# A change to a kernel

A Trainium2 kernel in raw Bass. Each change is traced through the code before it is run; then its result is given, and at the end why.

## The inputs

The reference program's inputs, by name, type and shape:

~~~text
x: float32 [4, 1024, 1024]
ctx_512: float32 [4, 1024, 256]
L0_xattn_W_k: float32 [256, 256]
L0_xattn_b_k: float32 [256]
L0_xattn_ln_gamma: float32 [1024]
L0_xattn_ln_beta: float32 [1024]
L0_ffn_gate_w: float32 [1024, 8]
L0_ffn_w1: float32 [8, 1024, 3584]
L0_ffn_w2: float32 [8, 3584, 1024]
L0_ffn_w3: float32 [8, 1024, 3584]
~~~

## The kernel

This version passes the check below. Parts that the changes do not touch are left out, as marked.

~~~python
import concourse.bass as bass
from concourse import mybir
from contextlib import ExitStack
F32 = mybir.dt.float32
F32R = mybir.dt.float32r
I32 = mybir.dt.int32
U32 = mybir.dt.uint32
ALU = mybir.AluOpType
ACT = mybir.ActivationFunctionType
AX = mybir.AxisListType
P = 128
BATCH, SEQ, D = 4, 1024, 1024
CD = 256
E, M = 8, 3584
T = BATCH * SEQ
KT = D // P
MT = M // P
BANK = 512
UNIT = 4
UNITS = SEQ // (UNIT * P)
BT = SEQ // P
LIST = T
NOROW = T
SB = 3
PADROW = E * LIST
TAB = E * LIST + 4 * P
SLOTS = (2 * T // P + E + 2 * E) // SB
META = 32
assert SLOTS < META
LN_EPS, SIM_EPS = 1e-5, 1e-6
SIM_SCALE = 1024 ** -0.5
class Chain:
    def __init__(self, eng, sem, base, per_pass):
        self.eng, self.sem, self.base, self.n, self.per_pass = eng, sem, base, 0, per_pass
    def __call__(self, ins):
        self.n += 1
        ins.then_inc(self.sem, 1)
        self.eng.wait_ge(self.sem, self.base + self.n)
    def close(self):
        assert self.n == self.per_pass, (self.n, self.per_pass)
def attend_and_route(nc, x, ctx_in, W_k, b_k, gamma, beta, gate_w, x1_out, x2_rows, table, meta):
    RING_PRE = 2
    RING_B = 12 + UNITS * 18
    with ExitStack() as st:
        def sb(name, shape, dt=F32):
            return st.enter_context(nc.sbuf_tensor(name, shape, dt))
        def sem(name):
            return st.enter_context(nc.semaphore(name))
        xin = sb("xin", [P, UNITS, UNIT, D])
        ctxt = sb("ctxt", [P, BT, CD])
        wk_in = sb("wk_in", [P, 2, CD])
        wkT = sb("wkT", [P, 2, CD])
        bk_row = sb("bk_row", [1, CD])
        ones_row = sb("ones_row", [1, BANK])
        gam = sb("gam", [P, D])
        bet = sb("bet", [P, D])
# ... lines 57 to 59 left out
        before = sb("before", [P, P])
        ctxT = sb("ctxT", [P, 2, SEQ])
        kvT = sb("kvT", [P, 2, SEQ])
        kv = sb("kv", [P, BT, CD])
        pn = sb("pn", [P, 2, D])
        pT = sb("pT", [P, KT, UNIT * P])
        oT = sb("oT", [P, 2, UNIT * P])
        z = sb("z", [P, 2, D])
        x1 = sb("x1", [P, 2, D])
        x2 = sb("x2", [P, 2, D])
        x2T = sb("x2T", [P, 2, KT, P])
        st_a = sb("st_a", [P, UNIT, 2, 6])
        mv_a = sb("mv_a", [P, UNIT, 2])
        rs_a = sb("rs_a", [P, UNIT])
        st_s = sb("st_s", [P, 2, 2, 6])
        mv_s = sb("mv_s", [P, 2, 2])
        rs_s = sb("rs_s", [P, 2])
        st_b = sb("st_b", [P, 2, 2, 6])
        mv_b = sb("mv_b", [P, 2, 2])
        rs_b = sb("rs_b", [P, 2])
# ... lines 80 to 86 left out
        lg = sb("lg", [P, BT, E])
        pr = sb("pr", [P, BT, E])
        t0 = sb("t0", [P, BT, E])
        oh1 = sb("oh1", [P, BT, E])
        oh2 = sb("oh2", [P, BT, E])
        both = sb("both", [P, BT, E])
        m1 = sb("m1", [P, BT])
        m2 = sb("m2", [P, BT])
        mk = sb("mk", [P, BT])
        msum = sb("msum", [P, BT])
        posf = sb("posf", [P, 2, BT])
        posi = sb("posi", [P, 2, BT], I32)
        rec = sb("rec", [P, 2, BT, 2], I32)
        rowid = sb("rowid", [P, BT], I32)
        pref = sb("pref", [P, E], I32)
        preff = sb("preff", [P, E])
        eidf = sb("eidf", [P, E])
        ebase = sb("ebase", [P, E])
        lbase = sb("lbase", [P, E])
        empty = sb("empty", [P, TAB // P, 2], I32)
        zrow = sb("zrow", [1, D])
        c8 = sb("c8", [P, 12, E])
        i8 = sb("i8", [P, 2, E], I32)
        sidx = sb("sidx", [1, META, E], I32)
        sl = sb("sl", [1, 8, META, E])
        metaf = sb("metaf", [1, 4, META])
        ring = st.enter_context(nc.psum_tensor("ring", [P, 2, BANK], F32))
        simp = st.enter_context(nc.psum_tensor("simp", [P, 2, D], F32))
        rout = st.enter_context(nc.psum_tensor("rout", [P, BANK], F32))
        lgp = rout[:, 0:BT * E].rearrange("p (t e) -> p t e", e=E)
        rkp = rout[:, BT * E:2 * BT * E].rearrange("p (t e) -> p t e", e=E)
        totp = rout[:, 2 * BT * E:2 * BT * E + E]
        s_const = sem("s_const")
        s_pool = sem("s_pool")
        s_mask = sem("s_mask")
        s_init = sem("s_init")
        s_ctx = sem("s_ctx")
        s_xin = [sem(f"s_xin{i}") for i in range(UNITS)]
        s_ring = sem("s_ring")
        s_ev = sem("s_ev")
# ... lines 127 to 132 left out
        s_z1 = sem("s_z1")
        s_nmx = sem("s_nmx")
        s_exp = sem("s_exp")
        s_x1 = sem("s_x1")
        s_mvb = sem("s_mvb")
        s_rsb = sem("s_rsb")
        s_x2 = sem("s_x2")
        s_st = [sem(f"s_st{i}") for i in range(2)]
        s_lg = sem("s_lg")
        s_lgr = sem("s_lgr")
        s_pe = sem("s_pe")
        s_both = sem("s_both")
        s_rk = sem("s_rk")
        s_rec = sem("s_rec")
        s_scat = sem("s_scat")
        s_dv = sem("s_dv")
        s_pq = sem("s_pq")
        xr = x.rearrange("b (t p) d -> (b t) p d", p=P)
        outr = x1_out.rearrange("b (t p) d -> (b t) p d", p=P)
        x2r = x2_rows[0:T, :].rearrange("(t p) d -> t p d", p=P)
        block = st.enter_context(nc.Block())
        @block.sync
        def _(sp):
            sp.dma_start(wk_in[:, :, :], W_k.rearrange("(a p) c -> p a c", p=P)).then_inc(s_const, 16)
            sp.dma_start(bk_row[:, :], b_k.rearrange("(a n) -> a n", a=1)).then_inc(s_const, 16)
            sp.dma_start(gam[:, :], gamma.partition_broadcast(P)).then_inc(s_const, 16)
            sp.dma_start(bet[:, :], beta.partition_broadcast(P)).then_inc(s_const, 16)
            sp.dma_start(gw[:, :, :], gate_w.rearrange("(k p) e -> p k e", p=P)).then_inc(s_const, 16)
            with sp.Fori(0, BATCH) as b:
                sp.wait_ge(s_ev, b * RING_B)
                sp.dma_start(ctxt[:, :, :],
                             ctx_in[bass.ds(b, 1)].rearrange("b (t p) c -> p (b t) c", p=P)).then_inc(s_ctx, 16)
                for u in range(UNITS):
                    sp.wait_ge(s_x1, b * BT)
                    sp.dma_start(xin[:, u, :, :], xr[bass.ds(b * BT + u * UNIT, UNIT)].rearrange(
                        "t p d -> p t d")).then_inc(s_xin[u], 16)
                for t in range(BT):
                    sp.wait_ge(s_x1, b * BT + t + 1)
                    sp.dma_start(outr[bass.ds(b * BT + t, 1)].rearrange("t p d -> (t p) d"),
                                 x1[:, t % 2, :]).then_inc(s_st[t % 2], 16)
                    sp.wait_ge(s_x2, b * BT + t + 1)
                    sp.dma_start(x2r[bass.ds(b * BT + t, 1)].rearrange("t p d -> (t p) d"),
                                 x2[:, t % 2, :]).then_inc(s_st[t % 2], 16)
            for i in range(2):
                sp.wait_ge(s_st[i], BATCH * BT // 2 * 32)
        @block.gpsimd
        def _(pool):
            step = Chain(pool, s_pool, 0, 13)
            nc.gpsimd.memset(leps[:, :], LN_EPS).then_inc(s_mask, 1)
            nc.gpsimd.memset(seps[:, :], SIM_EPS / SIM_SCALE ** 2).then_inc(s_mask, 1)
            nc.gpsimd.memset(onesm[:, :], 1.0).then_inc(s_mask, 1)
            nc.gpsimd.memset(zrow[:, :], 0.0).then_inc(s_mask, 1)
            nc.gpsimd.memset(ones_row[:, :], 1.0).then_inc(s_mask, 1)
            nc.gpsimd.memset(mhalf[:, :], -0.5).then_inc(s_mask, 1)
            step(nc.gpsimd.memset(ident[:, :], 1.0))
            step(nc.gpsimd.affine_select(out=ident[:, :], in_=ident[:, :], compare_op=ALU.is_equal, fill=0.0,
                                         base=0, pattern=[[1, P]], channel_multiplier=-1))
            step(nc.gpsimd.memset(before[:, :], 1.0))
            step(nc.gpsimd.affine_select(out=before[:, :], in_=before[:, :], compare_op=ALU.is_gt, fill=0.0,
                                         base=0, pattern=[[1, P]], channel_multiplier=-1))
            step(nc.gpsimd.iota(pref[:, :], [[-1, E]], base=E, channel_multiplier=0))
            step(nc.gpsimd.tensor_copy(preff[:, :], pref[:, :]))
            step(nc.gpsimd.tensor_scalar(eidf[:, :], preff[:, :], -1.0, float(E), ALU.mult, ALU.add))
            step(nc.gpsimd.tensor_scalar(ebase[:, :], eidf[:, :], float(LIST), None, ALU.mult))
            step(nc.gpsimd.tensor_copy(lbase[:, :], ebase[:, :]))
            step(nc.gpsimd.iota(rowid[:, :], [[P, BT]], base=0, channel_multiplier=1))
            step(nc.gpsimd.iota(sidx[:, :, :], [[1, META], [0, E]], base=0, channel_multiplier=0))
            step(nc.gpsimd.iota(empty[:, :, 0:1], [[0, TAB // P], [0, 1]], base=NOROW, channel_multiplier=0))
            step(nc.gpsimd.iota(empty[:, :, 1:2], [[0, TAB // P], [0, 1]], base=0, channel_multiplier=0))
            step.close()
            pool.dma_start(table.rearrange("(p n) c -> p (n c)", p=P),
                           empty[:, :, :].rearrange("p n c -> p (n c)")).then_inc(s_init, 16)
            pool.wait_ge(s_mask, 6)
            pool.dma_start(x2_rows[T:T + 1, :], zrow[:, :]).then_inc(s_init, 16)
            pool.wait_ge(s_init, 32)
            with pool.Fori(0, BATCH) as b:
                step = Chain(pool, s_pq, b * (UNITS * (1 + UNIT * 2)), UNITS * (1 + UNIT * 2))
                def sim_rstd(t):
                    pool.wait_ge(s_mvs, b * BT + t + 1)
                    step(nc.gpsimd.tensor_tensor(ve[:, 4 + t % 2:5 + t % 2], mv_s[:, t % 2, 1:2], seps[:, :],
                                                 ALU.add))
                    nc.gpsimd.tensor_tensor(rs_s[:, t % 2:t % 2 + 1], ve[:, 4 + t % 2:5 + t % 2], mhalf[:, 0:1],
                                            ALU.pow).then_inc(s_rss, 1)
                def row_rstd(t):
                    pool.wait_ge(s_mvb, b * BT + t + 1)
                    step(nc.gpsimd.tensor_tensor(ve[:, 8 + t % 2:9 + t % 2], mv_b[:, t % 2, 1:2], leps[:, 0:1],
                                                 ALU.add))
                    nc.gpsimd.tensor_tensor(rs_b[:, t % 2:t % 2 + 1], ve[:, 8 + t % 2:9 + t % 2], mhalf[:, 0:1],
                                            ALU.pow).then_inc(s_rsb, 1)
                for u in range(UNITS):
                    pool.wait_ge(s_mva, b * UNITS + u + 1)
                    step(nc.gpsimd.tensor_tensor(ve[:, 0:UNIT], mv_a[:, :, 1], leps[:, :], ALU.add))
                    nc.gpsimd.tensor_tensor(rs_a[:, :], ve[:, 0:UNIT], mhalf[:, :], ALU.pow).then_inc(s_rsa, 1)
                    for what, t in SCHEDULE:
                        if what == "stats":
                            sim_rstd(u * UNIT + t)
                        elif what == "x1":
                            row_rstd(u * UNIT + t)
                step.close()
                pool.wait_ge(s_rec, b + 1)
                pool.wait_ge(s_init, 32)
                for c in range(2):
                    for t in range(BT):
                        pool.indirect_dma_start(
                            out=table, out_offset=bass.IndirectOffsetOnAxis(ap=posi[:, c, t:t + 1], axis=0),
                            in_=rec[:, c, t, :], in_offset=None).then_inc(s_scat, 16)
            pool.wait_ge(s_scat, BATCH * 2 * BT * 16)
        @block.tensor
        def _(pe):
            pe.wait_ge(s_pool, 2)
            pe.wait_ge(s_mask, 6)
            pe.wait_ge(s_const, 80)
            for dc in range(2):
                for c in range(2):
                    mm = pe.transpose(ring[:, dc, c * P:(c + 1) * P], wk_in[:, dc, c * P:(c + 1) * P], ident[:, :])
                mm.then_inc(s_ring, 1)
            with pe.Fori(0, BATCH) as b:
# ... lines 250 to 260 left out
                for dc in range(2):
                    for jh in range(2):
                        pe.wait_ge(s_ev, g0 + max(n - 1, 4))
                        o = ring[:, n % 2, :]
                        for c in range(2):
                            pe.matmul(o, wkT[:, c, dc * P:(dc + 1) * P], ctxT[:, c, jh * BANK:(jh + 1) * BANK],
                                      start=(c == 0), stop=False)
                        pe.matmul(o, bk_row[:, dc * P:(dc + 1) * P], ones_row[:, :], start=False,
                                  stop=True).then_inc(s_ring, 1)
                        n += 1
                for q in range(BT // 2):
# ... lines 272 to 279 left out
                    n += 1
                for u in range(UNITS):
                    for t in range(UNIT):
                        pe.wait_ge(s_pn, b * BT + u * UNIT + t + 1)
# ... lines 284 to 300 left out
                    def sim(t):
                        pe.wait_ge(s_z1, b * BT + t - 1 if t >= 2 else b * BT)
                        for h in range(2):
                            for dc in range(2):
                                mm = pe.matmul(simp[:, t % 2, h * BANK:(h + 1) * BANK],
                                               oT[:, dc, (t % UNIT) * P:(t % UNIT + 1) * P],
                                               kvT[:, dc, h * BANK:(h + 1) * BANK], start=(dc == 0), stop=(dc == 1))
                        mm.then_inc(s_sim, 1)
                    sim(u * UNIT)
# ... lines 310 to 339 left out
        def _(act):
            def put(out, in_):
                nc.scalar.activation(out, in_, ACT.Copy).then_inc(s_ev, 1)
            for dc in range(2):
                act.wait_ge(s_ring, dc + 1)
                put(wkT[:, :, dc * P:(dc + 1) * P], ring[:, dc, 0:2 * P].rearrange("p (c j) -> p c j", c=2))
            with act.Fori(0, BATCH) as b:
                g0 = b * RING_B + RING_PRE
                n = 0
                for c in range(2):
                    for jh in range(2):
                        act.wait_ge(s_ring, g0 + n + 1)
                        put(ctxT[:, c, jh * BANK:(jh + 1) * BANK], ring[:, n % 2, :])
                        n += 1
                for dc in range(2):
                    for jh in range(2):
                        act.wait_ge(s_ring, g0 + n + 1)
                        put(kvT[:, dc, jh * BANK:(jh + 1) * BANK], ring[:, n % 2, :])
                        n += 1
                for q in range(BT // 2):
                    act.wait_ge(s_ring, g0 + n + 1)
                    put(kv[:, 2 * q:2 * q + 2, :], ring[:, n % 2, :].rearrange("p (h c) -> p h c", h=2))
                    n += 1
                for u in range(UNITS):
                    for t in range(UNIT):
                        for h in range(2):
                            act.wait_ge(s_ring, g0 + n + 1)
                            put(pT[:, 4 * h:4 * h + 4, t * P:(t + 1) * P],
                                ring[:, n % 2, :].rearrange("p (k i) -> p k i", k=4))
                            n += 1
                    for dc in range(2):
                        act.wait_ge(s_ring, g0 + n + 1)
                        put(oT[:, dc, :], ring[:, n % 2, :])
                        n += 1
                    for what, t in SCHEDULE:
                        t += u * UNIT
                        if what == "scores":
                            act.wait_ge(s_nmx, b * BT + t + 1)
                            nc.scalar.activation(z[:, t % 2, :], z[:, t % 2, :], ACT.Exp, bias=nmx[:, t % 2:t % 2 + 1],
                                                 accum_out=esum[:, t % 2:t % 2 + 1]).then_inc(s_exp, 1)
                        elif what == "x2":
                            for h in range(2):
                                act.wait_ge(s_ring, g0 + n + 1)
                                put(x2T[:, t % 2, 4 * h:4 * h + 4, :],
                                    ring[:, n % 2, :].rearrange("p (k i) -> p k i", k=4))
                                n += 1
                act.wait_ge(s_lgr, b + 1)
                nc.scalar.activation(pr[:, :, :], lg[:, :, :], ACT.Exp).then_inc(s_pe, 1)
        @block.vector
        def _(dve):
            V = nc.vector
            def loaded():
                dve.wait_ge(s_const, 80)
            dve.wait_ge(s_pool, 13)
            dve.wait_ge(s_const, 80)
            with dve.Fori(0, BATCH) as b:
                step = Chain(dve, s_dv, b * DV_STEPS, DV_STEPS)
                def stats(t):
                    dve.wait_ge(s_sim, b * BT + t + 1)
                    V.bn_stats(st_s[:, t % 2, 0, :], simp[:, t % 2, 0:BANK])
                    step(V.bn_stats(st_s[:, t % 2, 1, :], simp[:, t % 2, BANK:D]))
                    loaded()
                    V.bn_aggr(mv_s[:, t % 2, :], st_s[:, t % 2, :, :].rearrange("p a s -> p (a s)")
                              ).then_inc(s_mvs, 1)
                def scores(t):
                    dve.wait_ge(s_mvs, b * BT + t + 1)
                    zt = z[:, t % 2, :]
                    V.scalar_tensor_tensor(out=zt, in0=simp[:, t % 2, :], scalar=mv_s[:, t % 2, 0:1], in1=gam[:, :],
                                           op0=ALU.subtract, op1=ALU.mult).then_inc(s_z1, 1)
                    dve.wait_ge(s_rss, b * BT + t + 1)
                    dve.wait_ge(s_z1, b * BT + t + 1)
                    step(V.scalar_tensor_tensor(out=zt, in0=zt, scalar=rs_s[:, t % 2:t % 2 + 1], in1=bet[:, :],
                                                op0=ALU.mult, op1=ALU.add))
                    V.tensor_reduce(nmx[:, t % 2:t % 2 + 1], zt, AX.X, ALU.max, negate=True).then_inc(s_nmx, 1)
                def x1_tile(u, t):
                    g = u * UNIT + t
                    dve.wait_ge(s_exp, b * BT + g + 1)
                    step(V.reciprocal(rsum[:, g % 2:g % 2 + 1], esum[:, g % 2:g % 2 + 1]))
                    if g >= 2:
                        dve.wait_ge(s_st[g % 2], b * (BT // 2 * 32) + 32 * (g // 2))
                    else:
                        dve.wait_ge(s_st[g % 2], b * (BT // 2 * 32))
                    V.scalar_tensor_tensor(out=x1[:, g % 2, :], in0=z[:, g % 2, :], scalar=rsum[:, g % 2:g % 2 + 1],
                                           in1=xin[:, u, t, :], op0=ALU.mult, op1=ALU.add).then_inc(s_x1, 1)
                    dve.wait_ge(s_x1, b * BT + g + 1)
                    V.bn_stats(st_b[:, g % 2, 0, :], x1[:, g % 2, 0:BANK])
                    step(V.bn_stats(st_b[:, g % 2, 1, :], x1[:, g % 2, BANK:D]))
                    loaded()
                    V.bn_aggr(mv_b[:, g % 2, :], st_b[:, g % 2, :, :].rearrange("p a s -> p (a s)")
                              ).then_inc(s_mvb, 1)
                def x2_tile(g):
                    dve.wait_ge(s_mvb, b * BT + g + 1)
                    dve.wait_ge(s_rsb, b * BT + g + 1)
                    dve.wait_ge(s_lg, b * BT + max(g - 1, 0))
                    V.tensor_scalar(x2[:, g % 2, :], x1[:, g % 2, :], mv_b[:, g % 2, 0:1], rs_b[:, g % 2:g % 2 + 1],
                                    ALU.subtract, ALU.mult).then_inc(s_x2, 1)
                for u in range(UNITS):
                    dve.wait_ge(s_xin[u], b * 16 + 16)
                    for t in range(UNIT):
                        V.bn_stats(st_a[:, t, 0, :], xin[:, u, t, 0:BANK])
                        last = V.bn_stats(st_a[:, t, 1, :], xin[:, u, t, BANK:D])
                    step(last)
                    loaded()
                    for t in range(UNIT):
                        last = V.bn_aggr(mv_a[:, t, :], st_a[:, t, :, :].rearrange("p a s -> p (a s)"))
                    last.then_inc(s_mva, 1)
                    dve.wait_ge(s_mva, b * UNITS + u + 1)
                    dve.wait_ge(s_rsa, b * UNITS + u + 1)
                    for t in range(UNIT):
                        g = 12 + u * 18 + 2 * t - 4 + RING_PRE
                        if t >= 2:
                            dve.wait_ge(s_ring, b * RING_B + g + 2)
                        elif u == 1:
                            dve.wait_ge(s_ring, b * RING_B + 12 + 8 + RING_PRE)
                        else:
                            dve.wait_ge(s_ring, b * RING_B)
                        V.tensor_scalar(pn[:, t % 2, :], xin[:, u, t, :], mv_a[:, t, 0:1], rs_a[:, t:t + 1],
                                        ALU.subtract, ALU.mult).then_inc(s_pn, 1)
                    for what, t in SCHEDULE:
                        if what == "stats":
                            stats(u * UNIT + t)
                        elif what == "scores":
                            scores(u * UNIT + t)
                        elif what == "x1":
                            x1_tile(u, t)
                        else:
                            x2_tile(u * UNIT + t)
                def wide(a):
                    return a.unsqueeze(2).to_broadcast([P, BT, E])
                def pref_b():
                    return preff[:, :].unsqueeze(1).to_broadcast([P, BT, E])
# ... lines 471 to 473 left out
                dve.wait_ge(s_pe, b + 1)
                step(V.tensor_reduce(msum[:, :], pr[:, :, :], AX.X, ALU.add))
                step(V.reciprocal(m2[:, :], msum[:, :]))
                step(V.tensor_tensor(pr[:, :, :], pr[:, :, :], wide(m2[:, :]), ALU.mult))
                def choose(top, onehot):
                    step(V.tensor_reduce(top, pr[:, :, :], AX.X, ALU.max))
                    step(V.tensor_tensor(t0[:, :, :], pr[:, :, :], wide(top), ALU.is_equal))
                    step(V.tensor_tensor(t0[:, :, :], t0[:, :, :], pref_b(), ALU.mult))
                    step(V.tensor_reduce(mk[:, :], t0[:, :, :], AX.X, ALU.max))
                    step(V.tensor_tensor(onehot, t0[:, :, :], wide(mk[:, :]), ALU.is_equal))
                choose(m1[:, :], oh1[:, :, :])
                step(V.scalar_tensor_tensor(out=pr[:, :, :], in0=oh1[:, :, :], scalar=-2.0, in1=pr[:, :, :],
                                            op0=ALU.mult, op1=ALU.add))
                choose(m2[:, :], oh2[:, :, :])
                V.tensor_tensor(both[:, :, :], oh1[:, :, :], oh2[:, :, :], ALU.add).then_inc(s_both, 1)
                step(V.tensor_tensor(msum[:, :], m1[:, :], m2[:, :], ALU.add))
                step(V.reciprocal(mk[:, :], msum[:, :]))
                dve.wait_ge(s_scat, b * (2 * BT * 16))
                for c, top in enumerate((m1, m2)):
                    V.tensor_tensor(rec[:, c, :, 1].bitcast(F32), top[:, :], mk[:, :], ALU.mult)
                    step(V.tensor_copy(rec[:, c, :, 0], rowid[:, :]))
                dve.wait_ge(s_rk, b + 1)
                step(V.tensor_tensor(t0[:, :, :], rkp, lbase[:, :].unsqueeze(1).to_broadcast([P, BT, E]), ALU.add))
                for c, oh in enumerate((oh1, oh2)):
                    step(V.tensor_tensor(oh[:, :, :], oh[:, :, :], t0[:, :, :], ALU.mult))
                    step(V.tensor_reduce(posf[:, c, :], oh[:, :, :], AX.X, ALU.add))
                step(V.tensor_tensor(lbase[:, :], lbase[:, :], totp, ALU.add))
                step(V.tensor_scalar(rowid[:, :], rowid[:, :], float(SEQ), None, ALU.add))
                V.tensor_copy(posi[:, :, :], posf[:, :, :]).then_inc(s_rec, 1)
                step.close()
            step = Chain(dve, s_dv, BATCH * DV_STEPS, 38)
            cnt, has, blk, nsl, two, end, beg, th = (c8[:, i, :] for i in range(8))
            tmp, tm2 = c8[:, 8, :], c8[:, 9, :]
            step(V.tensor_tensor(cnt, lbase[:, :], ebase[:, :], ALU.subtract))
            step(V.tensor_scalar(has, cnt, 1.0, None, ALU.min))
            step(V.tensor_scalar(i8[:, 0, :], cnt, float(P - 1), None, ALU.add))
            step(V.tensor_scalar(i8[:, 1, :], i8[:, 0, :], 7, None, ALU.logical_shift_right))
            step(V.tensor_copy(tmp, i8[:, 1, :]))
            step(V.tensor_scalar(tmp, tmp, 2.0, None, ALU.max))
            step(V.tensor_tensor(blk, tmp, has, ALU.mult))
            step(V.tensor_scalar(i8[:, 0, :], blk, 2.0, 86.0, ALU.add, ALU.mult))
            step(V.tensor_scalar(i8[:, 1, :], i8[:, 0, :], 8, None, ALU.logical_shift_right))
            step(V.tensor_copy(nsl, i8[:, 1, :]))
            step(V.scalar_tensor_tensor(out=two, in0=nsl, scalar=3.0, in1=blk, op0=ALU.mult, op1=ALU.subtract))
            step(V.tensor_tensor(th, nsl, two, ALU.subtract))
            step(V.tensor_copy(tmp, nsl))
            step(V.tensor_copy(tm2[:, 0:1], tmp[:, 0:1]))
            step(V.tensor_tensor(tm2[:, 1:E], tmp[:, 1:E], tmp[:, 0:E - 1], ALU.add))
            step(V.tensor_copy(tmp[:, 0:2], tm2[:, 0:2]))
            step(V.tensor_tensor(tmp[:, 2:E], tm2[:, 2:E], tm2[:, 0:E - 2], ALU.add))
            step(V.tensor_copy(end[:, 0:4], tmp[:, 0:4]))
            step(V.tensor_tensor(end[:, 4:E], tmp[:, 4:E], tmp[:, 0:E - 4], ALU.add))
            step(V.tensor_tensor(beg, end, nsl, ALU.subtract))
            def by_slot(a):
                return a[0:1, :].unsqueeze(1).to_broadcast([1, META, E])
# ... lines 529 to 534 left out
            step(V.tensor_tensor(over, i_in, by_slot(th), ALU.subtract))
            step(V.tensor_scalar(t_a, over, 0.0, float(-P), ALU.max, ALU.mult))
            step(V.scalar_tensor_tensor(out=t_a, in0=i_in, scalar=float(SB * P), in1=t_a, op0=ALU.mult, op1=ALU.add))
            step(V.tensor_tensor(t_a, t_a, by_slot(ebase[:, :]), ALU.add))
            step(V.tensor_tensor(t_a, t_a, mine, ALU.mult))
            step(V.tensor_reduce(metaf[:, 1, :], t_a, AX.X, ALU.add))
            step(V.tensor_scalar(t_b, over, 0.0, None, ALU.is_ge))
            step(V.tensor_scalar(t_b, t_b, -1.0, float(SB), ALU.mult, ALU.add))
            step(V.tensor_tensor(t_b, t_b, mine, ALU.mult))
            step(V.tensor_reduce(metaf[:, 3, :], t_b, AX.X, ALU.add))
            step(V.tensor_tensor(t_a, mine, by_slot(eidf[:, :]), ALU.mult))
            step(V.tensor_reduce(metaf[:, 0, :], t_a, AX.X, ALU.add))
            is3, pl = sl[:, 6, :, 0], sl[:, 7, :, 0]
            V.tensor_scalar(is3, metaf[:, 3, :], float(SB), None, ALU.is_equal)
            step(V.tensor_scalar(pl, metaf[:, 1, :], float(2 * P - PADROW), None, ALU.add))
            V.tensor_tensor(pl, pl, is3, ALU.mult).then_inc(s_dv, 1)
            dve.wait_ge(s_dv, BATCH * DV_STEPS + 39)
            V.tensor_scalar(metaf[:, 2, :], pl, float(PADROW), None, ALU.add).then_inc(s_dv, 1)
            dve.wait_ge(s_dv, BATCH * DV_STEPS + 40)
            V.tensor_copy(meta[:, :, :], metaf[:, :, :]).then_inc(s_dv, 1)
            step.close()
SCHEDULE = [("stats", 0), ("stats", 1), ("scores", 0), ("scores", 1), ("x1", 0), ("stats", 2), ("x2", 0),
            ("scores", 2), ("x1", 1), ("stats", 3), ("x2", 1), ("scores", 3), ("x1", 2), ("x2", 2), ("x1", 3),
            ("x2", 3)]
DV_STEPS = UNITS * (1 + UNIT * 4) + 1 + 3 + 5 + 1 + 5 + 2 + 2 + 1 + 4 + 2
def experts(nc, w1, w3, w2, out, x2_rows, table, meta):
    STEP4 = MT // 4 - 1
    with ExitStack() as st:
        def sb(name, shape, dt=F32):
            return st.enter_context(nc.sbuf_tensor(name, shape, dt))
        def sem(name):
            return st.enter_context(nc.semaphore(name))
        raw13 = [sb(f"raw13_{i}", [P, 2, KT, 2 * P]) for i in range(2)]
        raw2 = [sb(f"raw2_{i}", [P, 2, D]) for i in range(2)]
        hi13 = [sb(f"hi13_{i}", [P, 2, KT, P], F32R) for i in range(2)]
        lo13 = [sb(f"lo13_{i}", [P, 2, KT, P], F32R) for i in range(2)]
        hi2 = [sb(f"hi2_{i}", [P, D], F32R) for i in range(2)]
        lo2 = [sb(f"lo2_{i}", [P, D], F32R) for i in range(2)]
        xg = sb("xg", [P, SB, D])
        xhi = sb("xhi", [P, KT, SB * P], F32R)
        xlo = sb("xlo", [P, KT, SB * P], F32R)
        sil = sb("sil", [P, SB * P])
        hid = sb("hid", [P, SB * P])
        hhi = [sb(f"hhi_{i}", [P, SB * P], F32R) for i in range(2)]
        hlo = [sb(f"hlo_{i}", [P, SB * P], F32R) for i in range(2)]
        y = sb("y", [P, SB, D])
        id_g = sb("id_g", [P, SB, 2], I32)
        id_s = sb("id_s", [P, SB, 2], I32)
        ident = sb("ident2", [P, P])
        p1 = st.enter_context(nc.psum_tensor("p1", [P, BANK], F32))
        p3 = st.enter_context(nc.psum_tensor("p3", [P, BANK], F32))
        acc = st.enter_context(nc.psum_tensor("acc", [P, SB, D], F32))
        s_raw13 = [sem(f"s_raw13_{i}") for i in range(2)]
        s_raw2 = [sem(f"s_raw2_{i}") for i in range(2)]
        s_hi13 = sem("s_hi13")
        s_lo13 = sem("s_lo13")
        s_hi2 = sem("s_hi2")
        s_lo2 = sem("s_lo2")
        s_h1 = sem("s_h1")
        s_h3 = sem("s_h3")
        s_sil = sem("s_sil")
        s_hid = sem("s_hid")
        s_hhi = sem("s_hhi")
        s_hlo = sem("s_hlo")
        s_out = sem("s_out")
        s_t = sem("s_t")
        s_thi = sem("s_thi")
        s_tlo = sem("s_tlo")
        s_ya = sem("s_ya")
        s_yd = sem("s_yd")
        s_idg = sem("s_idg")
        s_ids = sem("s_ids")
        s_xg = sem("s_xg")
        s_sc = sem("s_sc")
        s_id = sem("s_id")
        out_rows = out.rearrange("b s d -> (b s) d")
        w1v = w1.rearrange("e (k p) m -> e p k m", p=P)
        w3v = w3.rearrange("e (k p) m -> e p k m", p=P)
        w2v = w2.rearrange("e (m p) d -> e p m d", p=P)
        block = st.enter_context(nc.Block())
        def slot_value(eng, row, s, most):
            return eng.value_load(meta[0:1, row, bass.ds(s, 1)], min_val=0, max_val=most)
        @block.sync
        def _(sp):
            def load(e, pair, parity, s):
                if not (isinstance(pair, int) and pair == 0 and isinstance(s, int)):
                    sp.wait_ge(s_lo13, s * MT + pair * 2 - 2)
                sp.dma_start(raw13[parity][:, 0], w1v[bass.ds(e, 1), :, :, bass.ds(pair * 2 * P, 2 * P)].rearrange(
                    "e p k m -> (e p) k m")).then_inc(s_raw13[parity], 16)
                sp.dma_start(raw13[parity][:, 1], w3v[bass.ds(e, 1), :, :, bass.ds(pair * 2 * P, 2 * P)].rearrange(
                    "e p k m -> (e p) k m")).then_inc(s_raw13[parity], 16)
                if not (isinstance(pair, int) and pair == 0 and isinstance(s, int)):
                    sp.wait_ge(s_lo2, s * MT + pair * 2 - 2)
                sp.dma_start(raw2[parity][:, :, :], w2v[bass.ds(e, 1), :, bass.ds(pair * 2, 2), :].rearrange(
                    "e p m d -> (e p) m d")).then_inc(s_raw2[parity], 16)
            e0 = slot_value(sp, 0, 0, E - 1)
            load(e0, 0, 0, 0)
            with sp.Fori(0, SLOTS) as s:
                nb = slot_value(sp, 3, s, SB)
                with sp.If(nb >= 2):
                    e = slot_value(sp, 0, s, E - 1)
                    with sp.Fori(0, MT // 4 - 1) as i:
                        load(e, i * 2 + 1, 1, s)
                        load(e, i * 2 + 2, 0, s)
                    load(e, MT // 2 - 1, 1, s)
                nxt = slot_value(sp, 3, s + 1, SB)
                with sp.If(nxt >= 2):
                    e = slot_value(sp, 0, s + 1, E - 1)
                    load(e, 0, 0, s + 1)
        @block.scalar
        def _(act):
            def split13(s, fills, par4):
                j, half = par4 // 2, par4 % 2
                act.wait_ge(s_raw13[j], (s * (MT // 4) + fills) * 32)
                nc.scalar.activation(hi13[par4 % 2][:, :, :, :].rearrange("p a k c -> p (a k) c"),
                                     raw13[j][:, :, :, half * P:(half + 1) * P].rearrange("p a k c -> p (a k) c"),
                                     ACT.Copy).then_inc(s_hi13, 1)
            def tile(s, base, q, quad, last):
                g = s * MT + base
                if not last:
                    act.wait_ge(s_h3, g + q)
                    split13(s, quad + (1 if q == 3 else 0), (q + 1) % 4)
                act.wait_ge(s_h1, g + q + 1)
                act.wait_ge(s_hid, g + q)
                nc.scalar.activation(sil[:, :], p1[:, 0:SB * P], ACT.Silu).then_inc(s_sil, 1)
                act.wait_ge(s_raw2[q // 2], (s * (MT // 4) + quad) * 16)
                nc.scalar.activation(hi2[q % 2][:, :], raw2[q // 2][:, q % 2, :], ACT.Copy).then_inc(s_hi2, 1)
                act.wait_ge(s_hid, g + q + 1)
                nc.scalar.activation(hhi[q % 2][:, :], hid[:, :], ACT.Copy).then_inc(s_hhi, 1)
            def rows_split(n):
                for q in range(2 * SB):
                    blk, k = q // 2, 4 * (q % 2)
                    act.wait_ge(s_t, n * (2 * SB) + q + 1)
                    nc.scalar.activation(xhi[:, k:k + 4, blk * P:(blk + 1) * P],
                                         (p1, p3)[q % 2][:, :].rearrange("p (k i) -> p k i", k=4),
                                         ACT.Copy).then_inc(s_thi, 1)
            rows_split(0)
            split13(0, 1, 0)
            with act.Fori(0, SLOTS) as s:
                nb = slot_value(act, 3, s, SB)
                nxt = slot_value(act, 3, s + 1, SB)
                with act.If(nb >= 2):
                    with act.Fori(0, STEP4) as i:
                        for q in range(4):
                            tile(s, i * 4, q, i + 1, False)
                    for q in range(4):
                        tile(s, STEP4 * 4, q, STEP4 + 1, q == 3)
                    rows_split(s + 1)
                with act.If(nxt >= 2):
                    split13(s + 1, 1, 0)
                with act.If(nb >= 2):
                    act.wait_ge(s_ids, s * 32 + 32)
                    act.wait_ge(s_out, s + 1)
                    act.wait_ge(s_sc, s * (SB * 16))
                    for j in range(SB):
                        last = nc.scalar.activation(y[:, j, 0:BANK], acc[:, j, 0:BANK], ACT.Copy,
                                                    scale=id_s[:, j, 1:2].bitcast(F32))
                    last.then_inc(s_ya, 1)
        @block.vector
        def _(dve):
            V = nc.vector
            def split13(s, m, par4):
                j, half = par4 // 2, par4 % 2
                g = s * MT + m
                dve.wait_ge(s_hi13, g + 1)
                V.tensor_tensor(lo13[par4 % 2][:, :, :, :].rearrange("p a k c -> p (a k) c"),
                                raw13[j][:, :, :, half * P:(half + 1) * P].rearrange("p a k c -> p (a k) c"),
                                hi13[par4 % 2][:, :, :, :].rearrange("p a k c -> p (a k) c").bitcast(F32),
                                ALU.subtract).then_inc(s_lo13, 1)
            def tile(s, base, q, last):
                g = s * MT + base
                if not last:
                    split13(s, base + (q + 1), (q + 1) % 4)
                dve.wait_ge(s_h3, g + q + 1)
                dve.wait_ge(s_sil, g + q + 1)
                dve.wait_ge(s_hlo, g + q)
                V.tensor_tensor(hid[:, :], sil[:, :], p3[:, 0:SB * P], ALU.mult).then_inc(s_hid, 1)
                dve.wait_ge(s_hi2, g + q + 1)
                V.tensor_tensor(lo2[q % 2][:, :], raw2[q // 2][:, q % 2, :], hi2[q % 2][:, :].bitcast(F32),
                                ALU.subtract).then_inc(s_lo2, 1)
                dve.wait_ge(s_hhi, g + q + 1)
                V.tensor_tensor(hlo[q % 2][:, :], hid[:, :], hhi[q % 2][:, :].bitcast(F32),
                                ALU.subtract).then_inc(s_hlo, 1)
            def rows_split(n):
                for q in range(2 * SB):
                    blk, k = q // 2, 4 * (q % 2)
                    dve.wait_ge(s_thi, n * (2 * SB) + q + 1)
                    V.tensor_tensor(xlo[:, k:k + 4, blk * P:(blk + 1) * P],
                                    (p1, p3)[q % 2][:, :].rearrange("p (k i) -> p k i", k=4),
                                    xhi[:, k:k + 4, blk * P:(blk + 1) * P].bitcast(F32),
                                    ALU.subtract).then_inc(s_tlo, 1)
            rows_split(0)
            split13(0, 0, 0)
            with dve.Fori(0, SLOTS) as s:
                nb = slot_value(dve, 3, s, SB)
                nxt = slot_value(dve, 3, s + 1, SB)
                with dve.If(nb >= 2):
                    with dve.Fori(0, STEP4) as i:
                        for q in range(4):
                            tile(s, i * 4, q, False)
                    for q in range(4):
                        tile(s, STEP4 * 4, q, q == 3)
                    rows_split(s + 1)
                with dve.If(nxt >= 2):
                    split13(s + 1, 0, 0)
                with dve.If(nb >= 2):
                    dve.wait_ge(s_ids, s * 32 + 32)
                    dve.wait_ge(s_out, s + 1)
                    dve.wait_ge(s_sc, s * (SB * 16))
                    for j in range(SB):
                        last = V.tensor_scalar(y[:, j, BANK:D], acc[:, j, BANK:D], id_s[:, j, 1:2].bitcast(F32), None,
                                               ALU.mult)
                    last.then_inc(s_yd, 1)
        @block.tensor
        def _(pe):
            def hidden(s, m, par, nb, after_rows):
# ... lines 751 to 757 left out
                for a, (bank, done) in enumerate(((p1, s_h1), (p3, s_h3))):
# ... lines 759 to 765 left out
                    mm.then_inc(done, 1)
            def down(s, m, par, nb, first, last, blocks=None):
                g = s * MT + m
                pe.wait_ge(s_hlo, g + 1)
                pe.wait_ge(s_lo2, g + 1)
                for j in blocks if blocks is not None else range(nb):
                    for h in range(2):
                        o = acc[:, j, h * BANK:(h + 1) * BANK]
                        rows, cols = slice(j * P, (j + 1) * P), slice(h * BANK, (h + 1) * BANK)
                        pe.matmul(o, hhi[par][:, rows], hi2[par][:, cols], start=first, stop=False)
                        pe.matmul(o, hhi[par][:, rows], lo2[par][:, cols], start=False, stop=False)
                        mm = pe.matmul(o, hlo[par][:, rows], hi2[par][:, cols], start=False, stop=last)
                return mm
            def turn(n, q, first=False):
                blk, k = q // 2, 4 * (q % 2)
                if q == 0:
                    pe.wait_ge(s_xg, n * (SB * 16) + SB * 16)
                if q >= 2:
                    pe.wait_ge(s_tlo, n * (2 * SB) + q - 1)
                elif not first:
                    pe.wait_ge((s_sil, s_hid)[q], n * MT)
                for j in range(4):
                    mm = pe.transpose((p1, p3)[q % 2][:, j * P:(j + 1) * P], xg[:, blk, (k + j) * P:(k + j + 1) * P],
                                      ident[:, :])
                mm.then_inc(s_t, 1)
            def slot(s, nb):
# ... lines 792 to 808 left out
                turn(s + 1, 5)
            pe.wait_ge(s_id, 2)
            for h in range(2):
                for c in range(4):
                    pe.transpose(acc[:, SB - 1, h * BANK + c * P:h * BANK + (c + 1) * P], ident[:, :], ident[:, :])
            for q in range(2 * SB):
                turn(0, q, first=True)
            with pe.Fori(0, SLOTS) as s:
# ... lines 817 to 819 left out
                with pe.If(nb == 2):
                    slot(s, 2)
        @block.gpsimd
        def _(pool):
            pool.memset(ident[:, :], 1.0).then_inc(s_id, 1)
            pool.wait_ge(s_id, 1)
            nc.gpsimd.affine_select(out=ident[:, :], in_=ident[:, :], compare_op=ALU.is_equal, fill=0.0,
                                    base=0, pattern=[[1, P]], channel_multiplier=-1).then_inc(s_id, 1)
            def records(s, to, done):
                place = slot_value(pool, 1, s, E * LIST)
                third = slot_value(pool, 2, s, E * LIST)
                pool.dma_start(to[:, 0:2, :], table[bass.ds(place, 2 * P), :].rearrange("(j p) c -> p j c", p=P)
                               ).then_inc(done, 16)
                pool.dma_start(to[:, 2, :], table[bass.ds(third, P), :]).then_inc(done, 16)
            def gather(n):
                records(n, id_g, s_idg)
                pool.wait_ge(s_idg, n * 32 + 32)
                pool.wait_ge(s_id, 2)
                for j in range(SB):
                    pool.indirect_dma_start(out=xg[:, j, :], out_offset=None, in_=x2_rows,
                                            in_offset=bass.IndirectOffsetOnAxis(ap=id_g[:, j, 0:1], axis=0)
                                            ).then_inc(s_xg, 16)
            gather(0)
            with pool.Fori(0, SLOTS) as s:
                nb = slot_value(pool, 3, s, SB)
                with pool.If(nb >= 2):
                    pool.wait_ge(s_t, s * (2 * SB) + 2 * SB)
                    pool.wait_ge(s_xg, s * (SB * 16) + SB * 16)
                    gather(s + 1)
                    records(s, id_s, s_ids)
                    pool.wait_ge(s_ids, s * 32 + 32)
                    pool.wait_ge(s_ya, s + 1)
                    pool.wait_ge(s_yd, s + 1)
                    for j in range(SB):
                        pool.wait_ge(s_id, 2)
                        pool.indirect_dma_start(
                            out=out_rows, out_offset=bass.IndirectOffsetOnAxis(ap=id_s[:, j, 0:1], axis=0),
                            in_=y[:, j, :], in_offset=None, compute_op=ALU.add, bounds_check=T - 1,
                            oob_is_err=False).then_inc(s_sc, 16)
                        pool.wait_ge(s_sc, s * (SB * 16) + (j + 1) * 16)
def moe_kernel(nc, x, ctx_in, W_k, b_k, gamma, beta, gate_w, w1, w2, w3, out):
    x2_rows = nc.dram_tensor("x2_rows", [T + 1, D], F32, kind="Internal").ap()
    table = nc.dram_tensor("table", [TAB, 2], I32, kind="Internal").ap()
    with nc.sbuf_tensor("meta", [1, 4, META], I32) as meta:
        attend_and_route(nc, x, ctx_in, W_k, b_k, gamma, beta, gate_w, out, x2_rows, table, meta)
        experts(nc, w1, w3, w2, out, x2_rows, table, meta)
_INS = ['x', 'ctx_512', 'L0_xattn_W_k', 'L0_xattn_b_k', 'L0_xattn_ln_gamma', 'L0_xattn_ln_beta', 'L0_ffn_gate_w',
        'L0_ffn_w1', 'L0_ffn_w2', 'L0_ffn_w3']
def kernel(**inputs):
    import numpy as _np
    import concourse.bacc as _bacc
    from concourse.bass_utils import run_bass_kernel_spmd as _run
    nc = _bacc.Bacc("TRN2", target_bir_lowering=False, num_devices=1)
    arrays, args = {}, []
    for name in _INS:
        a = _np.ascontiguousarray(inputs[name])
        arrays[f"in_{name}"] = a
        args.append(nc.dram_tensor(f"in_{name}", a.shape, mybir.dt.from_np(a.dtype), kind="ExternalInput").ap())
    args.append(nc.dram_tensor("out_x", (BATCH, SEQ, D), F32, kind="ExternalOutput").ap())
# ... lines 879 to 882 left out
~~~

## The check

Each version is built for the chip and then run in the instruction-level simulator with its race detector on. The run must end, and the outputs must be finite and agree with the reference within bounds. A version can fail by a data race, a semaphore race, a deadlock, NaN or inf, wrong values, a read of memory that it has not written, or a refusal by the build. The simulator fills memory that was never written with NaN and refuses most reads of bytes that still belong to an earlier tile.

## Change 1, to the kernel above

~~~diff
--- before.py
+++ after.py
@@ -98,6 +98,7 @@
         posi = sb("posi", [P, 2, BT], I32)
         rec = sb("rec", [P, 2, BT, 2], I32)
         rowid = sb("rowid", [P, BT], I32)
+        seqs = sb("seqs", [P, BT], I32)
         pref = sb("pref", [P, E], I32)
         preff = sb("preff", [P, E])
         eidf = sb("eidf", [P, E])
@@ -144,6 +145,7 @@
         s_both = sem("s_both")
         s_rk = sem("s_rk")
         s_rec = sem("s_rec")
+        s_row = sem("s_row")
         s_scat = sem("s_scat")
         s_dv = sem("s_dv")
         s_pq = sem("s_pq")
@@ -177,7 +179,7 @@
                 sp.wait_ge(s_st[i], BATCH * BT // 2 * 32)
         @block.gpsimd
         def _(pool):
-            step = Chain(pool, s_pool, 0, 13)
+            step = Chain(pool, s_pool, 0, 14)
             nc.gpsimd.memset(leps[:, :], LN_EPS).then_inc(s_mask, 1)
             nc.gpsimd.memset(seps[:, :], SIM_EPS / SIM_SCALE ** 2).then_inc(s_mask, 1)
             nc.gpsimd.memset(onesm[:, :], 1.0).then_inc(s_mask, 1)
@@ -196,6 +198,7 @@
             step(nc.gpsimd.tensor_scalar(ebase[:, :], eidf[:, :], float(LIST), None, ALU.mult))
             step(nc.gpsimd.tensor_copy(lbase[:, :], ebase[:, :]))
             step(nc.gpsimd.iota(rowid[:, :], [[P, BT]], base=0, channel_multiplier=1))
+            step(nc.gpsimd.iota(seqs[:, :], [[0, BT]], base=SEQ, channel_multiplier=0))
             step(nc.gpsimd.iota(sidx[:, :, :], [[1, META], [0, E]], base=0, channel_multiplier=0))
             step(nc.gpsimd.iota(empty[:, :, 0:1], [[0, TAB // P], [0, 1]], base=NOROW, channel_multiplier=0))
             step(nc.gpsimd.iota(empty[:, :, 1:2], [[0, TAB // P], [0, 1]], base=0, channel_multiplier=0))
@@ -230,7 +233,7 @@
                             row_rstd(u * UNIT + t)
                 step.close()
                 pool.wait_ge(s_rec, b + 1)
-                pool.wait_ge(s_init, 32)
+                nc.gpsimd.tensor_tensor(rowid[:, :], rowid[:, :], seqs[:, :], ALU.add).then_inc(s_row, 1)
                 for c in range(2):
                     for t in range(BT):
                         pool.indirect_dma_start(
@@ -388,17 +391,15 @@
         @block.vector
         def _(dve):
             V = nc.vector
-            def loaded():
-                dve.wait_ge(s_const, 80)
-            dve.wait_ge(s_pool, 13)
+            dve.wait_ge(s_pool, 14)
             dve.wait_ge(s_const, 80)
             with dve.Fori(0, BATCH) as b:
                 step = Chain(dve, s_dv, b * DV_STEPS, DV_STEPS)
                 def stats(t):
                     dve.wait_ge(s_sim, b * BT + t + 1)
                     V.bn_stats(st_s[:, t % 2, 0, :], simp[:, t % 2, 0:BANK])
-                    step(V.bn_stats(st_s[:, t % 2, 1, :], simp[:, t % 2, BANK:D]))
-                    loaded()
+                    V.bn_stats(st_s[:, t % 2, 1, :], simp[:, t % 2, BANK:D])
+                    dve.drain()
                     V.bn_aggr(mv_s[:, t % 2, :], st_s[:, t % 2, :, :].rearrange("p a s -> p (a s)")
                               ).then_inc(s_mvs, 1)
                 def scores(t):
@@ -423,8 +424,8 @@
                                            in1=xin[:, u, t, :], op0=ALU.mult, op1=ALU.add).then_inc(s_x1, 1)
                     dve.wait_ge(s_x1, b * BT + g + 1)
                     V.bn_stats(st_b[:, g % 2, 0, :], x1[:, g % 2, 0:BANK])
-                    step(V.bn_stats(st_b[:, g % 2, 1, :], x1[:, g % 2, BANK:D]))
-                    loaded()
+                    V.bn_stats(st_b[:, g % 2, 1, :], x1[:, g % 2, BANK:D])
+                    dve.drain()
                     V.bn_aggr(mv_b[:, g % 2, :], st_b[:, g % 2, :, :].rearrange("p a s -> p (a s)")
                               ).then_inc(s_mvb, 1)
                 def x2_tile(g):
@@ -437,9 +438,8 @@
                     dve.wait_ge(s_xin[u], b * 16 + 16)
                     for t in range(UNIT):
                         V.bn_stats(st_a[:, t, 0, :], xin[:, u, t, 0:BANK])
-                        last = V.bn_stats(st_a[:, t, 1, :], xin[:, u, t, BANK:D])
-                    step(last)
-                    loaded()
+                        V.bn_stats(st_a[:, t, 1, :], xin[:, u, t, BANK:D])
+                    dve.drain()
                     for t in range(UNIT):
                         last = V.bn_aggr(mv_a[:, t, :], st_a[:, t, :, :].rearrange("p a s -> p (a s)"))
                     last.then_inc(s_mva, 1)
@@ -489,6 +489,7 @@
                 step(V.tensor_tensor(msum[:, :], m1[:, :], m2[:, :], ALU.add))
                 step(V.reciprocal(mk[:, :], msum[:, :]))
                 dve.wait_ge(s_scat, b * (2 * BT * 16))
+                dve.wait_ge(s_row, b)
                 for c, top in enumerate((m1, m2)):
                     V.tensor_tensor(rec[:, c, :, 1].bitcast(F32), top[:, :], mk[:, :], ALU.mult)
                     step(V.tensor_copy(rec[:, c, :, 0], rowid[:, :]))
@@ -498,7 +499,6 @@
                     step(V.tensor_tensor(oh[:, :, :], oh[:, :, :], t0[:, :, :], ALU.mult))
                     step(V.tensor_reduce(posf[:, c, :], oh[:, :, :], AX.X, ALU.add))
                 step(V.tensor_tensor(lbase[:, :], lbase[:, :], totp, ALU.add))
-                step(V.tensor_scalar(rowid[:, :], rowid[:, :], float(SEQ), None, ALU.add))
                 V.tensor_copy(posi[:, :, :], posf[:, :, :]).then_inc(s_rec, 1)
                 step.close()
             step = Chain(dve, s_dv, BATCH * DV_STEPS, 38)
@@ -556,7 +556,7 @@
 SCHEDULE = [("stats", 0), ("stats", 1), ("scores", 0), ("scores", 1), ("x1", 0), ("stats", 2), ("x2", 0),
             ("scores", 2), ("x1", 1), ("stats", 3), ("x2", 1), ("scores", 3), ("x1", 2), ("x2", 2), ("x1", 3),
             ("x2", 3)]
-DV_STEPS = UNITS * (1 + UNIT * 4) + 1 + 3 + 5 + 1 + 5 + 2 + 2 + 1 + 4 + 2
+DV_STEPS = 2 * BT + 1 + 3 + 5 + 1 + 5 + 2 + 2 + 1 + 4 + 1
 def experts(nc, w1, w3, w2, out, x2_rows, table, meta):
     STEP4 = MT // 4 - 1
     with ExitStack() as st:
@@ -581,6 +581,7 @@
         id_g = sb("id_g", [P, SB, 2], I32)
         id_s = sb("id_s", [P, SB, 2], I32)
         ident = sb("ident2", [P, P])
+        ticks = sb("ticks", [P, 2])
         p1 = st.enter_context(nc.psum_tensor("p1", [P, BANK], F32))
         p3 = st.enter_context(nc.psum_tensor("p3", [P, BANK], F32))
         acc = st.enter_context(nc.psum_tensor("acc", [P, SB, D], F32))
@@ -607,6 +608,7 @@
         s_xg = sem("s_xg")
         s_sc = sem("s_sc")
         s_id = sem("s_id")
+        s_tick = sem("s_tick")
         out_rows = out.rearrange("b s d -> (b s) d")
         w1v = w1.rearrange("e (k p) m -> e p k m", p=P)
         w3v = w3.rearrange("e (k p) m -> e p k m", p=P)
@@ -831,32 +833,36 @@
                 pool.dma_start(to[:, 0:2, :], table[bass.ds(place, 2 * P), :].rearrange("(j p) c -> p j c", p=P)
                                ).then_inc(done, 16)
                 pool.dma_start(to[:, 2, :], table[bass.ds(third, P), :]).then_inc(done, 16)
-            def gather(n):
+            def tick(n):
+                pool.wait_ge(s_tick, n + 1)
+                nc.gpsimd.tensor_tensor(ticks[:, 0:1], ticks[:, 0:1], ticks[:, 1:2], ALU.add).then_inc(s_tick, 1)
+            def gather(n, ticked):
                 records(n, id_g, s_idg)
                 pool.wait_ge(s_idg, n * 32 + 32)
-                pool.wait_ge(s_id, 2)
+                tick(ticked)
                 for j in range(SB):
                     pool.indirect_dma_start(out=xg[:, j, :], out_offset=None, in_=x2_rows,
                                             in_offset=bass.IndirectOffsetOnAxis(ap=id_g[:, j, 0:1], axis=0)
                                             ).then_inc(s_xg, 16)
-            gather(0)
+            nc.gpsimd.memset(ticks[:, :], 0.0).then_inc(s_tick, 1)
+            gather(0, 0)
             with pool.Fori(0, SLOTS) as s:
                 nb = slot_value(pool, 3, s, SB)
                 with pool.If(nb >= 2):
                     pool.wait_ge(s_t, s * (2 * SB) + 2 * SB)
                     pool.wait_ge(s_xg, s * (SB * 16) + SB * 16)
-                    gather(s + 1)
+                    gather(s + 1, s * 2 + 1)
                     records(s, id_s, s_ids)
                     pool.wait_ge(s_ids, s * 32 + 32)
                     pool.wait_ge(s_ya, s + 1)
                     pool.wait_ge(s_yd, s + 1)
+                    tick(s * 2 + 2)
                     for j in range(SB):
-                        pool.wait_ge(s_id, 2)
                         pool.indirect_dma_start(
                             out=out_rows, out_offset=bass.IndirectOffsetOnAxis(ap=id_s[:, j, 0:1], axis=0),
                             in_=y[:, j, :], in_offset=None, compute_op=ALU.add, bounds_check=T - 1,
                             oob_is_err=False).then_inc(s_sc, 16)
-                        pool.wait_ge(s_sc, s * (SB * 16) + (j + 1) * 16)
+                    pool.wait_ge(s_sc, s * (SB * 16) + SB * 16)
 def moe_kernel(nc, x, ctx_in, W_k, b_k, gamma, beta, gate_w, w1, w2, w3, out):
     x2_rows = nc.dram_tensor("x2_rows", [T + 1, D], F32, kind="Internal").ap()
     table = nc.dram_tensor("table", [TAB, 2], I32, kind="Internal").ap()
~~~

### Trace

1. Hunks in order.
- New `seqs` [P, BT] I32 (32 bytes a partition) and new semaphore `s_row`.
- Pool prologue: `Chain(pool, s_pool, 0, 14)`, one more iota writing `seqs`.
- Pool batch tail: `wait_ge(s_init, 32)` goes; `tensor_tensor(rowid, rowid, seqs, add)` with `s_row` comes.
- Vector: `loaded()` is deleted, the wait becomes `s_pool` 14, and three `step(bn_stats)` become plain bn_stats plus `dve.drain()` (st_s, st_b, st_a).
- Vector tail: `wait_ge(s_row, b)` is added, the rowid step removed.
- `DV_STEPS` is rewritten.
- Experts: `ticks` [P, 2], `s_tick`, `tick()`; `gather` has a second argument; `s_id` waits go from the Pool DMAs; the wait after each scatter-add becomes one wait after three.

2. Pool prologue count. Steps: ident 2, before 2, pref, preff, eidf, ebase, lbase, rowid make 10; seqs 11; sidx 12; empty twice 14. `close()` asserts 14, which holds. Tensor waits for `s_pool` 2, still the ident pair. Vector waits for 14, so it sees all of them.

3. Vector chain count. Per tile, `stats` has 0 steps, `scores` 1, `x1_tile` 1 (the reciprocal): 2*8 = 16. The unit head has 0. Tail: old term 1 for lines left out (471 to 473), then 3, 5, 1, 5, 2, 2 (rec), 1 (t0), 4, and 1 for `lbase`. The old tail ended in 2 for lbase and rowid, so the unseen term is unchanged. Total 41, as the constant gives. The post-loop chain starts at 164 and takes its base from the same name. Waits in trip b=0 run 1..41, b=2 83..123, b=3 124..164. The left-out Tensor lines may name other semaphores; nothing is claimed of them.

4. Does bn_aggr read finished statistics? The DVE page warns that the automatic flush after an op does not make a same-engine read safe. Here the code has an explicit `dve.drain()` between `V.bn_stats(st_s[:, t % 2, 1, :], ...)` and `V.bn_aggr`. The Trainium skill, under PSUM, states that a drain waits for the engine to go fully idle. Both bn_stats of a tile (all eight in the st_a case) precede the drain, so their writes are finished. How the race detector models a drain is not shown; by its stated meaning the pair is ordered.

5. Did the removed steps guard a later overwrite? For st_s slot 0: bn_aggr(0) increments `s_mvs`, and `scores(0)` waits `s_mvs >= b*8+1`; stats(2) comes after scores(0) in SCHEDULE. For st_b: x2(0) waits `s_mvb` 1 before x1(2). For st_a: `wait_ge(s_mva, b*UNITS+u+1)` precedes the next unit. For simp: Tensor's sim(2) waits `s_z1` 1, raised by the subtract in scores(0), after the drained statistics. Each reuse keeps its own wait.

6. rowid across engines. Batch b: the vector copies rowid into rec for c=0 and 1, each a waited step; only later does `posi` raise `s_rec` to b+1. Pool waits for that, then adds. So the add cannot overtake the reads. Vector in batch b waits `s_row >= b`: b=0 passes with the iota value; b=1 needs the first add; b=3 the third. Only one add is issued per `s_rec` value, so `s_row` is exactly b at that wait and no other increment can meet it. Between successive Pool adds, add b=1 follows `s_rec` 2, which follows `s_row` 1, so read-after-write on rowid is closed too.

7. Operand rules for the add: all three operands are int32 in SBUF on Pool, 8 values a partition, an exact integer add. rowid in batch 3 is 3072 + t*128 + p, as before. `seqs` is a constant 1024 from a zero-step iota.

8. The fourth add has no waiter. Could it collide with the experts' tensors laid over its bytes? The block ends afterwards. The final write of `meta` by vector likewise has no explicit wait here, while experts on every engine load `meta`; the block boundary is what orders finished engine work, and it covers the add by the same means.

9. Removed `s_init` wait. Before the loop `pool.wait_ge(s_init, 32)` already stands on the same queue, both DMAs giving 16. No further increments exist. posi and rec are covered by `s_rec`, which Pool waits for before the add and the sixteen scatters. The add does not write what they read.

10. Tick counts. memset raises `s_tick` to 1. gather(0, 0): waits 1, raises to 2. s=0: gather ticked=1 waits 2, to 3; tick(2) waits 3, to 4. s=1: waits 4, then 5, leaving 6. s=10: gather ticked=21 waits 22, having 2+20 = 22. The last active trip continues the same way; skipped slots add nothing, and the neighbouring `s_t` and `s_xg` counts use s likewise. Both `ticks` columns are written by the memset, waited for at 1. No deadlock and no unwritten read arises.

11. Removed `s_id` waits: ident2 is used only by Tensor, which waits for `s_id` 2 itself. Pool's gathers read id_g, covered by `wait_ge(s_idg, n*32+32)`.

12. Three accumulating DMAs in flight. The DMA page warns that an accumulate beside another access of the same bytes loses writes. Do blocks j=0,1,2 share rows of `out_rows`? The records are table[place, place+256) and table[third, +128). `pl` gives third = place+256 when `is3`, else PADROW. With three blocks these are 384 consecutive entries of one expert's list; with two, the third block is padding with id NOROW = 4096, beyond `bounds_check=T-1` and dropped. One expert's list holds a token at most once: `oh1` is pushed down by -2 before the second `choose`, so the two choices differ, and each position is unique. Unfilled entries are also 4096. No real row is shared within a slot.

13. Would a detector using whole tensors object anyway? The sixteen scatters into `table` already go out unwaited, also with a whole-tensor `out`, so rows are what count there; accumulation is a different mode, leaving some doubt. Between slots, the `s_sc` wait for s*48+48 demands all three DMAs in full. It precedes the next rewrite of id_s, and ScalarE and VectorE wait `s_sc >= s*48` before rewriting y. Sharing one semaphore is safe since only the full sum is awaited.

14. Space: experts sum near 158 KB a partition and grow by 8 bytes in the tensor itself, attend grows by 32; neither is close to 208 KiB.

15. Weighing: every count agrees and every new read has an earlier write with a wait. The riskiest access is the three overlapping scatter-adds, closed by the distinct tokens of one expert's list and `bounds_check=T - 1`; next is bn_aggr behind `dve.drain()`. The forecast is a pass, with remaining doubt on the detector's view of these two.

Verdict before the run: it passes the check (chance of passing: 80 in 100).

### Result

The version passed the check.

## Why change 1 passed

A near version deadlocked:

~~~text
DeadlockException: Deadlock detected!
simulate(): machine quiescent with 8 timeline(s) still parked — deadlock:
  Core 0: PL waits for an instruction of its own.
  The program has branches, so an instruction said to be still to come may never run.
  Core 0: PL is stuck at I-3385 (TensorTensor, kernel.py:838): s_tick (Sem159) is 2 and must be >= 3. PL I-3385 (TensorTensor, kernel.py:838) would add 1, but PL is stuck at it; 1 more instruction would add to it.
[cut]
~~~

From that version to this one:

~~~diff
--- before.py
+++ after.py
@@ -837,8 +837,8 @@
                 pool.wait_ge(s_tick, n + 1)
                 nc.gpsimd.tensor_tensor(ticks[:, 0:1], ticks[:, 0:1], ticks[:, 1:2], ALU.add).then_inc(s_tick, 1)
-            def gather(n):
+            def gather(n, ticked):
                 records(n, id_g, s_idg)
                 pool.wait_ge(s_idg, n * 32 + 32)
-                tick(n * 2)
+                tick(ticked)
                 for j in range(SB):
                     pool.indirect_dma_start(out=xg[:, j, :], out_offset=None, in_=x2_rows,
@@ -846,5 +846,5 @@
                                             ).then_inc(s_xg, 16)
             nc.gpsimd.memset(ticks[:, :], 0.0).then_inc(s_tick, 1)
-            gather(0)
+            gather(0, 0)
             with pool.Fori(0, SLOTS) as s:
                 nb = slot_value(pool, 3, s, SB)
@@ -852,10 +852,10 @@
                     pool.wait_ge(s_t, s * (2 * SB) + 2 * SB)
                     pool.wait_ge(s_xg, s * (SB * 16) + SB * 16)
-                    gather(s + 1)
+                    gather(s + 1, s * 2 + 1)
                     records(s, id_s, s_ids)
                     pool.wait_ge(s_ids, s * 32 + 32)
                     pool.wait_ge(s_ya, s + 1)
                     pool.wait_ge(s_yd, s + 1)
-                    tick(s * 2 + 3 - 2)
+                    tick(s * 2 + 2)
                     for j in range(SB):
                         pool.indirect_dma_start(
~~~

The new `tick` waits for a count that only Pool's own earlier memset and ticks can supply, so each argument must match the order on that queue. The memset raises `s_tick` to 1, and `gather(0, 0)` waits for 1 and leaves 2. At the start of active trip s the value is 2s+2. `gather(s + 1, s * 2 + 1)` waits for exactly that and leaves 2s+3, and `tick(s * 2 + 2)` waits for 2s+3 and leaves 2s+4.

The near version swapped the two counts. Its gather called `tick(n * 2)`, so at s=0 with n=1 it waited for 3 while the value was 2. The other tick, `tick(s * 2 + 3 - 2)`, would have waited only for 2, but it stood behind the blocked one on the same queue. The message says this: I-3385 is stuck, `s_tick` "is 2 and must be >= 3", and "1 more instruction would add to it". That instruction is likely the second tick. The rule, from the code and the message, is that a wait on an engine's own increments must be met by those issued before it.

The other risks hold too. `dve.drain()` stands before each `V.bn_aggr`, `dve.wait_ge(s_row, b)` guards `rowid`, and the three scatter-adds of a slot write distinct rows, since one expert's list holds a token at most once and padding ids of 4096 fall outside `bounds_check=T - 1`.

The trace in hindsight. The forecast was right. Step 10 decided it: waits of 2 and 3 at s=0, 4 and 5 at s=1, and 22 at s=10 against a value of 22, all of which recount correctly. Step 12 misnames a tensor: the code lowers `pr` by 2 where `oh1` is one, and leaves `oh1` as it is. Step 8 rested on a guess that the block boundary orders the fourth `rowid` add; no printed line shows it. Step 14 gave attend no total, and some of its buffers are left out. Step 3 took one step from left-out lines. The result settles the doubts of steps 4 and 13 for the checker: it accepted `dve.drain()` and the three overlapping scatter-adds on this input. It settles nothing about the chip.

To carry over. Where an engine waits on a semaphore that only its own earlier instructions raise, list those waits in queue order, for the prologue and the first loop trips, and compare each threshold with the count already reached.
